# A change to a kernel

A Trainium2 kernel in raw Bass for eight cores. Each change is traced through the code before it is run; then its result is given, and at the end why.

## The inputs

The reference program's inputs, by name, type and shape, before any split over the cores:

~~~text
x: float32 [2, 1024, 256]
cond_1024: float32 [2, 256]
L0_cond_W: float32 [512, 512]
L0_cond_W_b: float32 [512]
L0_cond_U: float32 [512, 256]
L0_cond_U_b: float32 [256]
L0_attn_Wq: float32 [1024, 128]
L0_attn_Wk: float32 [256, 128]
L0_attn_Wv: float32 [256, 128]
L0_attn_Wo: float32 [256, 1024]
L0_attn_q_phase_angle: float32 [16]
L0_attn_alibi_log_slopes: float32 [16]
L0_cond2_W1: float32 [256, 256]
L0_cond2_b1: float32 [256]
L0_cond2_W2: float32 [256, 256]
L0_cond2_b2: float32 [256]
L0_ffn_Wg: float32 [8, 256]
L0_ffn_bg: float32 [8]
L0_ffn_W1: float32 [8, 64, 256]
L0_ffn_W2: float32 [8, 256, 64]
~~~

## The kernel

This version passes the check below. Parts that the changes do not touch are left out, as marked.

~~~python
from contextlib import ExitStack
import concourse.bass as bass
import numpy as np
from concourse import mybir
F32 = mybir.dt.float32
F16 = mybir.dt.float16
U32 = mybir.dt.uint32
I32 = mybir.dt.int32
ACT = mybir.ActivationFunctionType
ALU = mybir.AluOpType
AX = mybir.AxisListType
P = 128
B, T, D = 2, 1024, 256
CORES = 8
STRIPES = CORES // B
ROWS = T // STRIPES
KT = D // P
G3 = 3 * D
GT = G3 // P
WSCALE = 64.0
STEPS = 16
CHUNKS = T // STEPS
QUAD = 4
# ... lines 24 to 30 stand in the diff
REP = HEADS // GROUPS
INNER = HEADS * HD
IC = INNER // P
NB = T // P
KEY_CHUNKS = P // STEPS
QW = P // STRIPES
HALF_T = T // 2
SCORE_SCALE = HD ** -0.5
POS_SCALE = 16.0
PEAK_SCALE = 32.0
MASKED, MASK_STEP = -60000.0, 32.0
RING = 4
LAG = 3
ROUND = 1.5 * 2.0 ** 23
TURN = (6.28125, 0.0019340515136718750, 2 * np.pi - 6.28125 - 0.0019340515136718750)
PI_BELOW = 3.1415925
EXPERTS, RANK = 8, 64
ER = EXPERTS * RANK
MT = ER // P
QB = ROWS // P
FFN_SCALE = 2.0
TOK, POS = 0, 1
class Kept:
    pass
class Programs:
    def __init__(self, sync, pool, act, dve, pe):
        self.sync, self.pool, self.act, self.dve, self.pe = sync, pool, act, dve, pe
def build(nc, ins, out):
    with ExitStack() as ctx:
        def sb(name, shape, dt=F32):
            return ctx.enter_context(nc.sbuf_tensor(name, shape, dt))
        kept = Kept()
        kept.ident = sb("ident", [P, P])
        kept.ident16, kept.ident_less = sb("ident16", [P, P], F16), sb("ident_less", [P, P], F16)
        kept.big_ident, kept.ident_by_key = sb("big_ident", [P, P], F16), sb("ident_by_key", [P, P], F16)
        kept.hist_hi, kept.hist_lo = (sb(name, [P, KT, NB, STEPS, KEY_CHUNKS], F16) for name in ("hist_hi", "hist_lo"))
        kept.stripe_is = sb("stripe_is", [P, STRIPES])
        kept.x_rows = sb("x_rows", [P, KT, ROWS])
        kept.wq_hi, kept.wq_lo = sb("wq_hi", [P, INNER], F16), sb("wq_lo", [P, INNER], F16)
        kept.wkv_hi, kept.wkv_lo = sb("wkv_hi", [P, 2, GROUPS * HD], F16), sb("wkv_lo", [P, 2, GROUPS * HD], F16)
        kept.woT_hi, kept.woT_lo = sb("woT_hi", [P, IC, D], F16), sb("woT_lo", [P, IC, D], F16)
        kept.w1_hi, kept.w1_lo = sb("w1_hi", [P, KT, ER], F16), sb("w1_lo", [P, KT, ER], F16)
        kept.wg_hi, kept.wg_lo = sb("wg_hi", [P, KT, EXPERTS], F16), sb("wg_lo", [P, KT, EXPERTS], F16)
        kept.w2T_hi, kept.w2T_lo = sb("w2T_hi", [P, MT, D], F16), sb("w2T_lo", [P, MT, D], F16)
        kept.bg_wide = sb("bg_wide", [P, EXPERTS])
        kept.gate = sb("gate", [P, KT])
        kept.spread = sb("spread", [64, ER], F16)
        kept.expert_no = sb("expert_no", [P, EXPERTS])
        kept.mask_q = sb("mask_q", [P, P], F16)
        kept.mask_k = sb("mask_k", [P, QW], F16)
        kept.wo_raw, kept.w1_raw, kept.w2_raw = sb("wo_raw", [P, IC, D]), sb("w1_raw", [P, KT, ER]), sb("w2_raw", [P, MT, D])
        kept.wg_raw = sb("wg_raw", [P, KT, EXPERTS])
        kept.select = sb("select", [P, STRIPES, P], F16)
        kept.q_a = sb("q_a", [P, GROUPS, NB, REP, QW], F16)
        kept.k_a = sb("k_a", [P, GROUPS, T], F16)
        kept.v_hi, kept.v_lo = sb("v_hi", [P, NB, GROUPS, 2 * HD], F16), sb("v_lo", [P, NB, GROUPS, 2 * HD], F16)
        with ExitStack() as phase:
            recurrence = gru_phase(nc, phase, ctx, ins, kept)
        with ExitStack() as phase:
            attention = attention_phase(nc, phase, ctx, out, kept)
        loaded = ctx.enter_context(nc.semaphore("loaded"))
        block = ctx.enter_context(nc.Block())
        @block.sync
        def _(sp):
            recurrence.sync(sp)
            sp.sem_inc(loaded, 1)
            attention.sync(sp)
        @block.gpsimd
        def _(pool):
            recurrence.pool(pool)
            pool.wait_ge(loaded, 1)
            attention.pool(pool)
        @block.scalar
        def _(act):
            recurrence.act(act)
            act.wait_ge(loaded, 1)
            attention.act(act)
        @block.vector
        def _(dve):
            recurrence.dve(dve)
# ... lines 111 to 117 left out
def gru_phase(nc, ctx, sems, ins, kept):
# ... lines 119 to 328 left out
        for to, name in ((ident_in_time, "big_ident"), (mask_q_in_time, "mask_q")):
            sp.dma_start(to[:, :], ins[name]).then_inc(keys_in, 16)
        for to, name in ((kept.big_ident, "big_ident"), (kept.mask_k, "mask_k"), (kept.spread, "spread")):
# ... lines 332 to 620 left out
    def run_dve(dve):
# ... lines 622 to 879 left out
        def compare_off():
            ratio = (SMALL / (AGREE * UP)) ** 2
# ... lines 882 to 926 left out
        def compare():
# ... lines 928 to 933 left out
            V.tensor_scalar(apart[:, :], worst[:, :], AGREE ** 2, None, ALU.is_gt).then_inc(counted, 1)
# ... lines 935 to 1267 left out
def attention_phase(nc, ctx, sems, out, kept):
# ... lines 1269 to 1306 left out
    mine_sums, mine_set = sem("mine_sums"), sem("mine_set")
    late_split = sem("late_split")
    LATE_PARTS = 1 + IC + 2 * KT + MT
    side_sums, side_hi, side_lo, side_copied = sem("side_sums"), sem("side_hi"), sem("side_lo"), sem("side_copied")
# ... lines 1311 to 1398 left out
    def run_act(act):
        A = nc.scalar.activation
        A(table_out[:, :], ident[:, 0:1], ACT.Exp)
        def side_high(j):
            kind, n, c = sides[j]
            bank = banks[SIDE_BANK[j]]
            act.wait_ge(side_sums, j + 1)
# ... lines 1406 to 1474 left out
    def run_dve(dve):
        V = nc.vector
        V.memset(weight_split16[:, :, :], 0.0)
        dve.wait_ge(mine_sums, 1)
# ... lines 1479 to 1568 left out
        V.scalar_tensor_tensor(out=logits[:, :, :], in0=l_bank[:, 0:QB * EXPERTS].rearrange("p (q e) -> p q e", q=QB), scalar=1 / WSCALE,
                               in1=kept.bg_wide[:, :].rearrange("p (a e) -> p a e", a=1).broadcast_to((P, QB, EXPERTS)),
                               op0=ALU.mult, op1=ALU.add).then_inc(router, 1)
        dve.wait_ge(router, 1)
        for q in range(QB):
            last = V.max(top[:, q, :], logits[:, q, :])
        last.then_inc(router, 1)
        dve.wait_ge(router, 2)
        V.tensor_tensor(margin[:, :], top[:, :, 0], top[:, :, 1], ALU.subtract).then_inc(margin_set, 1)
        for q in range(QB):
            last = V.max_index(top_no[:, q, :], top[:, q, :], logits[:, q, :])
        last.then_inc(router, 1)
        dve.wait_ge(router, 3)
        V.tensor_copy(top_no32[:, :, :], top_no[:, :, 0:2]).then_inc(router, 1)
        dve.wait_ge(router, 4)
        for q in range(QB):
            for n, to in enumerate((first, second)):
                last = V.tensor_scalar(to[:, q, :], kept.expert_no[:, :], top_no32[:, q, n:n + 1], FFN_SCALE / 2, ALU.is_equal, ALU.mult)
        last.then_inc(router, 1)
        dve.wait_ge(router, 5)
        V.tensor_tensor(lead[:, :, :], first[:, :, :], second[:, :, :], ALU.subtract).then_inc(router, 1)
        V.tensor_tensor(either[:, :, :], first[:, :, :], second[:, :, :], ALU.add).then_inc(router, 1)
        dve.wait_ge(router, 7)
        dve.wait_ge(tanh_set, 1)
        for to, done in ((weight_split16[:, :, 0:EXPERTS], weight_hi_set), (weight, weight_hi_set)):
            for q in range(QB):
                last = V.scalar_tensor_tensor(out=to[:, q, :], in0=lead[:, q, :], scalar=tanh[:, q:q + 1], in1=either[:, q, :],
                                              op0=ALU.mult, op1=ALU.add)
            last.then_inc(done, 1)
        dve.wait_ge(weight_hi_set, 2)
        V.tensor_tensor(weight_split16[:, :, LOW_ROW:LOW_ROW + EXPERTS], weight[:, :, :], weight_split16[:, :, 0:EXPERTS], ALU.subtract
                        ).then_inc(weight_split, 1)
        for q in range(QB):
            dve.wait_ge(h_set, q + 1)
            dve.wait_ge(weight_sums, q + 1)
            V.tensor_tensor(mixed[:, q, :, :], by_tile(w_bank[q], MT), hidden[:, q, :, :], ALU.mult).then_inc(mixed_set, 1)
        for q in range(QB):
            dve.wait_ge(mixed_hi_set, q + 1)
            V.tensor_tensor(mixed_lo[:, q, :, :], mixed[:, q, :, :], mixed_hi[:, q, :, :], ALU.subtract).then_inc(mixed_split, 1)
        for q in range(QB):
            at = slice(P * q, P * (q + 1))
            dve.wait_ge(out_sums, q + 1)
            V.scalar_tensor_tensor(out=outT[:, :, at], in0=by_tile(out_bank[q], KT), scalar=1 / WSCALE, in1=x1T[:, :, at],
                                   op0=ALU.mult, op1=ALU.add).then_inc(out_set, 1)
    def side_products(pe, j):
        MM = nc.tensor.matmul
        kind, n, c = sides[j]
        bank = banks[SIDE_BANK[j]]
        blocks = slice(HALF_NB * c, HALF_NB * (c + 1))
        if j >= AHEAD:
            pe.wait_ge(side_lo, parts_before[bank_before(j) + 1])
            if SIDE_AT_TILE[j] >= PER_GROUP:
                pe.wait_ge(att_set, 8)
        if kind == "k":
            cols = slice(P * n, P * (n + 1))
            for i, (w, h) in enumerate(((kept.wkv_hi, hist_hi), (kept.wkv_lo, hist_hi), (kept.wkv_hi, hist_lo))):
                mm = MM(bank[:, :], w[:, 0, cols], h[:, POS, blocks, :, :].rearrange("p b l j -> p (b l j)"), start=i == 0, stop=i == 2)
        elif kind == "q":
            pe.wait_ge(mine_set, 2)
            for pair in range(2):
                cols = slice(REP * HD * n + P * pair, REP * HD * n + P * (pair + 1))
                for i, (w, h) in enumerate(((kept.wq_hi, mine_hi), (kept.wq_lo, mine_hi), (kept.wq_hi, mine_lo))):
                    mm = MM(bank[:, :].rearrange("p (b a i) -> p a b i", a=2, b=NB)[:, pair, :, :], w[:, cols], h[:, :], start=(pair == 0 and i == 0), stop=True,
                            skip_group_check=True)
        else:
            for a in range(2):
                for i, (h, w) in enumerate(((hist_hi, kept.wkv_hi), (hist_hi, kept.wkv_lo), (hist_lo, kept.wkv_hi))):
                    mm = MM(bank[:, GROUPS * HD * a:GROUPS * HD * (a + 1)], h[:, TOK, 2 * n + a, :, :].rearrange("p l j -> p (l j)"), w[:, 1, :], start=(a == 0 and i == 0), stop=True,
                            skip_group_check=True)
        mm.then_inc(side_sums, 1)
    def own_queries(pe):
        for h, hist in enumerate((hist_hi, hist_lo)):
            for s in range(STRIPES):
                mm = nc.tensor.matmul(mine_bank[:, ROWS * h:ROWS * (h + 1)].rearrange("p (b j a) -> p b a j", b=NB, j=KEY_CHUNKS), kept.select[:, s, :],
                                      hist[:, POS, :, s::STRIPES, :], start=(h == 0 and s == 0), stop=True,
                                      skip_group_check=True)
        mm.then_inc(mine_sums, 1)
    def first_keys(pe):
        side_products(pe, 0)
    def first_products(pe):
        own_queries(pe)
        first_keys(pe)
    def forget_products(pe):
        pe.sem_inc(mine_sums, -1)
        pe.sem_inc(side_sums, -1)
    kept.own_queries, kept.first_keys, kept.first_products, kept.forget_products = own_queries, first_keys, first_products, forget_products
    def run_pe(pe):
        MM, turn = nc.tensor.matmul, nc.tensor.transpose
        def side(j):
            side_products(pe, j)
        def bank_of(turn_no):
            if turn_no >= 2:
                kind, i = turns[turn_no - 2]
                pe.wait_ge(*((peak_done, i + 1) if kind == "max" else (row_set, i + 1)))
            return m_bank[turn_no % 2]
        def maximum(i):
            g, qb, c = maxima[i]
            if i % PER_MAX in (0, HALF_NB):
                pe.wait_ge(side_hi, parts_before[needs(g, qb // HALF_NB) + 1])
            dst, width = bank_of(turns.index(("max", i))), max_width(i)
            masked = c == qb // HALF_NB
            mm = MM(dst[:, 0:width], q_a[0:67, g, qb, :, :].rearrange("p h i -> p (h i)"), k_a[0:67, g, HALF_T * c:HALF_T * c + width],
                    start=True, stop=True, skip_group_check=True)
            if masked:
                mm = MM(dst[:, width - P:width], big_ident[:, :], kept.mask_q[:, :], start=False, stop=True, skip_group_check=True)
            mm.then_inc(peak_sums, 1)
        def row(i):
            g, half = divmod(i, 2)
            pe.wait_ge(peak_set, i + 1)
            dst = bank_of(turns.index(("row", i)))
            for b in range(HALF_NB):
                qb = HALF_NB * half + b
                mm = MM(dst[0:1, P * b:P * (b + 1)], peak16[:, g, qb:qb + 1], ident16[:, :],
                        start=b == 0, stop=True, skip_group_check=True)
            mm.then_inc(row_turned, 1)
        def score(t):
            g, half, kb = tiles[t]
            if kb == 0:
                pe.wait_ge(row_set, 2 * g + half + 1)
            if kb == 0:
                pe.wait_ge(side_copied, copies_before[needs(g, half) + 1])
            if t >= 2:
                pe.wait_ge(probs_set, t - 1)
            dst = tile_view(s_bank[t % 2], t)
            keys, queries = slice(P * kb, P * (kb + 1)), slice(HALF_NB * half + first_block(t), HALF_NB * (half + 1))
            masked = kb >= HALF_NB * half
            MM(dst, k_a[0:97, g, keys], q_a[0:97, g, queries, :, :].rearrange("p b h i -> p (b h i)"), start=True, stop=False)
            mm = MM(dst, k_b[:, g, keys], q_b[:, g, queries, :, :].rearrange("p b h i -> p (b h i)"), start=False, stop=True)
            if masked:
                mm = MM(dst[:, 0:P], ident_by_key[:, :], kept.mask_k[:, :].rearrange("p (a q) -> p a q", a=1).broadcast_to((P, REP, QW)),
                        start=False, stop=True, skip_group_check=True)
            mm.then_inc(scores, 1)
        def use(t):
            g, half, kb = tiles[t]
            r = t % RING
            if t % PER_GROUP == 0 and g >= 2:
                pe.wait_ge(att_set, 8 * (g - 1))
            if g == 0 and kb % 2 == 0:
                pe.wait_ge(side_lo, parts_before[sides.index(("v", max(kb // 2, half), 0)) + 1])
            if kb == 0 and g:
                pe.wait_ge(side_lo, parts_before[max(j for j, i in enumerate(SIDE_BANK) if i == 4 + 2 * (g % 2) + half and SIDE_AT_TILE.get(j, 0) <= t) + 1])
            pe.wait_ge(probs_split, t + 1)
            dst = o_bank[g % 2][half][:, P * first_block(t):]
            for i, (p, v) in enumerate(((probs_hi, v_hi), (probs_hi, v_lo), (probs_lo, v_hi))):
                mm = MM(dst, v[:, kb, g, :], tile_view(p[r], t), start=(kb == 0 and i == 0), stop=True, skip_group_check=True)
            mm.then_inc(probs_used, 1)
        def outputs(g, q):
            at = slice(P * q, P * (q + 1))
            pe.wait_ge(*((att_split, 2 * g + q + 1) if g < GROUPS - 1 else (last_split, q + 1)))
            for m in range(KT):
                for c in (2 * g, 2 * g + 1):
                    for i, (w, a) in enumerate(((kept.woT_hi, att_hi), (kept.woT_lo, att_hi), (kept.woT_hi, att_lo))):
                        mm = MM(by_tile(y_bank[q], KT)[:, m, :], w[:, c, P * m:P * (m + 1)], a[:, c, at],
                                start=(g == 0 and m == 0 and c == 0 and i == 0), stop=True, skip_group_check=True)
            if g == GROUPS - 1:
                mm.then_inc(y_sums, 1)
        def mixture(q):
            at = slice(P * q, P * (q + 1))
            pe.wait_ge(f_split, q + 1)
            for k in range(KT):
                for n, (f, w) in enumerate(((f_hi, kept.wg_hi), (f_hi, kept.wg_lo), (f_lo, kept.wg_hi))):
                    mm = MM(l_bank[:, EXPERTS * q:EXPERTS * (q + 1)], f[:, k, at], w[:, k, :], start=(q == 0 and k == 0 and n == 0), stop=True,
                            skip_group_check=True)
            if q == QB - 1:
                mm.then_inc(logit_sums, 1)
            for m in range(MT):
# ... lines 1735 to 1850 left out
~~~

## The check

Each version is built for the chip and then run in the instruction-level simulator with its race detector on. The run must end, and the outputs must be finite and agree with the reference within bounds. A version can fail by a data race, a semaphore race, a deadlock, NaN or inf, wrong values, a read of memory that it has not written, or a refusal by the build. The simulator fills memory that was never written with NaN and refuses most reads of bytes that still belong to an earlier tile.

## Change 1, to the kernel above

~~~diff
--- before.py
+++ after.py
@@ -24,7 +24,7 @@
 HALVES = 2
 FINE, FINE_CHUNKS = STEPS // HALVES, HALVES * CHUNKS
 PASSES = 3
-AGREE = 2.0 ** -16
+AGREE = 2.0 ** -21
 SMALL = 1.5 * 2.0 ** -6
 UP = 1024.0
 HEADS, GROUPS, HD = 16, 4, 64
~~~

### Trace

1. The diff has one hunk.
   - `AGREE = 2.0 ** -16` becomes `AGREE = 2.0 ** -21`.
   - The name is a Python constant. Two printed uses follow from it: `ratio = (SMALL / (AGREE * UP)) ** 2` in `compare_off`, and `V.tensor_scalar(apart[:, :], worst[:, :], AGREE ** 2, None, ALU.is_gt).then_inc(counted, 1)` in `compare`.
   - No buffer, bank, shape, index, semaphore or wait is altered by the text itself.

2. The numbers come first.
   - Before: AGREE ** 2 = 2^-32. AGREE * UP = 2^-16 * 2^10 = 2^-6, SMALL = 1.5 * 2^-6, so ratio = 1.5^2 = 2.25.
   - After: AGREE ** 2 = 2^-42. AGREE * UP = 2^-11, the quotient is 1.5 * 2^5 = 48, and ratio = 2304.

3. Is 2^-42 a legal threshold for the instruction? The Trainium skill states for VectorE that an instruction immediate is fp32 and that the compute is fp32. The smallest normal fp32 value is 2^-126, so 2^-42 is exact and does not flush to zero. The operand count and dtypes of the `tensor_scalar` are unchanged. Legality holds.

4. Could 2304 overflow where it is used? It fits fp32 exactly, and even an fp16 value holds it, since 2304 lies below 65504 and is a multiple of 2 in [2048, 4096). The lines that consume `ratio` are left out, so its product cannot be formed. A product overflowing fp32 would need an operand near 2^117, which nothing printed suggests.

5. What does the threshold decide? `apart` becomes 1 where `worst` exceeds AGREE squared. The names `PASSES = 3`, `counted`, `FINE_CHUNKS = HALVES * CHUNKS` = 128 and `FINE = 8` point to a recurrence solved in chunks and then checked for agreement. A smaller threshold can only turn a "close enough" into an "apart". An error accepted before may now be refused; one refused before is never accepted by this comparison. In that direction the values cannot get worse through acceptance.

6. What happens on "apart"? The body of that decision is left out, but its attention side is printed. `first_products` runs `own_queries` and `first_keys`; these end in `mm.then_inc(mine_sums, 1)` and, for j = 0, `mm.then_inc(side_sums, 1)`. `forget_products` does `pe.sem_inc(mine_sums, -1)` and `pe.sem_inc(side_sums, -1)`. So products issued on an early history can be taken back and issued anew, on the same engine.

7. Do the counts close on that path?
   - First trip: mine_sums 0 to 1, side_sums 0 to 1. Forgotten: both 0. Issued again: both 1.
   - The consumers are `dve.wait_ge(mine_sums, 1)` and `act.wait_ge(side_sums, j + 1)`, with j = 0 wanting 1. The final counts match the path without a redo.

8. Could a consumer see the first count before it is taken back? `dve.wait_ge(mine_sums, 1)` stands in `run_dve` of the attention phase, after `recurrence.dve(dve)` in DVE's program. The ACT wait stands after `act.wait_ge(loaded, 1)`, and `loaded` is raised only after `recurrence.sync(sp)`. Each engine therefore passes through its own recurrence program first. Whether that program holds until the forgetting is done lies in left-out lines; the design has a dedicated undo, and the constant does not move it.

9. Does a redo accumulate onto stale PSUM? `own_queries` uses `start=(h == 0 and s == 0)`, and the key product uses `start=i == 0`. Assuming `start` gives `first_mm`, the Trainium skill says that clears the bank's written bits over the quadrants written, and later matmuls overwrite where bits are clear. The 128-column `w` and `select` write all 128 partitions, so every quadrant is cleared. A second issue yields fresh sums.

10. Might a tighter threshold make a loop endless? If refinement repeated until agreement, a rounding floor above 2^-21 would never agree. The printed `PASSES = 3` hints at a bound, but the loop is not printed, so no hang follows from a visible line.

11. Weighing: no printed line breaks. The riskiest effect is that the redo path is taken with this data; its printed lines balance the counts (`forget_products`) and restart the sums (`start=`). The remaining risk sits in the unseen fallback, as an unordered decrement or an unbounded repeat. The forecast is that the version will pass, perhaps with more recurrence work.

Verdict before the run: it passes the check (chance of passing: 69 in 100).

### Result

The version failed with a semaphore race.

~~~text
SemaphoreRace: PE (I-5161) decrements semaphore 213:att_side_sums from 1 to 0 but is not ordered with PE (I-5146): it can find less than the 1 it removes, which takes it below 0.
~~~

## Trying a fix

The message sets PE's decrement I-5161 of `att_side_sums` against PE's own I-5146. In `forget_products` that decrement is `pe.sem_inc(side_sums, -1)`; its +1 is most likely `mm.then_inc(side_sums, 1)` of `side_products(pe, 0)`, called by `first_keys`. That +1 fires when the matmul completes. A semaphore instruction runs on the sequencer and need not await completion, so the decrement can find 0. Queue order does not help. `AGREE = 2.0 ** -21` raises `ratio` in `compare_off` from 2.25 to 2304; likely more then counts as apart, and this data takes the undo that 2.25 spared it. A repair can hold PE until each count is 1 before removing it. `pe.sem_inc(mine_sums, -1)` has the same form, so both get a wait, inside `forget_products`, where every caller is covered and the threshold stays.

~~~diff
--- before.py
+++ after.py
@@ -1650,4 +1650,6 @@
         first_keys(pe)
     def forget_products(pe):
+        pe.wait_ge(mine_sums, 1)
+        pe.wait_ge(side_sums, 1)
         pe.sem_inc(mine_sums, -1)
         pe.sem_inc(side_sums, -1)
~~~

Each wait counts the matmul's increment, so both decrements come after it and find 1. The totals stay as they were: 1, 0, then 1 after the products are issued anew. The waits cannot block if both products precede the undo, as its two decrements require. The remaining risk is in left-out lines: a rewrite of the history or a consumer not ordered with the undo, or a fallback that the smaller threshold reaches for the first time. Chance of passing: 77 in 100.

The patched version passed the check.

The run confirms that two waits in `forget_products` clear the race with `AGREE = 2.0 ** -21` kept; the patched version was not run on a chip. The patch cures the fault and gives up PE's running ahead of those matmuls. The message named only the `side_sums` decrement, so the wait on `mine_sums` is not proven needed. That the threshold opened the undo path remains a guess at left-out lines. The printed code shows no other decrement to mend.

## Why change 1 failed

The deciding rule is from the Trainium skill's PSUM page: an increment attached to a matmul fires on its completion, while a sequencer instruction waits only until earlier instructions have been dispatched. One engine's queue therefore does not place a standalone decrement after the increment it removes. Before the change the same unguarded lines stood there, likely protected only because the undo path was not taken.

On a chip the same race exists by that page's rule, since the decrement can run with the matmul in flight. What follows if the count is taken below 0 is not settled here.

The trace in hindsight. Step 7 went wrong. It counted "Forgotten: both 0" on the assumption that each increment had landed before its decrement. Step 6 leaned on "on the same engine" for that order, although issue order on a queue is not completion order. The printed code showed the gap: no `pe.wait_ge` on either name stood in `forget_products`. Final sums that balance do not order the steps between.

Step 8 asked only about consumers on DVE and ACT, not about the decrement itself. Step 11 named an "unordered decrement" but placed it in the unseen fallback, while the decrements were printed. Its "no printed line breaks" was therefore false: the printed decrement of `side_sums` is the one the run refused, and that of `mine_sums` has the same form.

Step 5 read the direction of the threshold correctly, and steps 6 and 11 correctly saw that the undo path might be taken.

To carry over. When a change can send a run into a path that takes counts back, check that each standalone semaphore decrement is ordered after the completion increment it removes, by a wait for that increment, by a wait on something that comes after it, or, where the increment is on the same engine's own compute, by an explicit drain. Standing later in the same engine's queue is not such an order.
